# Graph attention layer with relation embeddings and top-2 mixture of experts

A Trainium2 kernel in raw Bass, and a series of changes to it. Each change is traced through the code, then its result is given.

`prepare` normalises 49 tiles of 128 nodes and stores their key, value and query data, and `edge_pass` gathers key and value rows for 261 groups of 768 edges and accumulates attention per destination node. `after_edges` finishes the node update, routes each node to two experts and scatters its row into `dram["xs"]`; `experts` runs 56 blocks of 256 rows through the two expert layers into `dram["ys"]`, and `combine` gathers two rows per node and adds them, weighted, to `x1`. In each phase most of the engines in use run their own `pipeline`: some unrolled leading steps, a `Fori` loop, and any unrolled trailing steps. Buffers rotate by slot, and semaphores order the engines: counters for compute instructions, and one counter per slot for most DMAs. The last tile starts at row 6122, so its first 22 rows repeat rows of the tile before.

## The inputs

The reference program's inputs, by name, type and shape:

~~~text
x: float32 [6250, 256]
src: int32 [200000]
dst: int32 [200000]
edge_type_64: int32 [200000]
L0_gnn_query_emb: float32 [256]
L0_gnn_Wq: float32 [256, 256]
L0_gnn_bq: float32 [256]
L0_gnn_Wk: float32 [256, 256]
L0_gnn_bk: float32 [256]
L0_gnn_Wv: float32 [256, 256]
L0_gnn_bv: float32 [256]
L0_gnn_rel_w: float32 [64, 64]
L0_gnn_Wo: float32 [256, 256]
L0_gnn_bo: float32 [256]
L0_gnn_gamma: float32 [256]
L0_gnn_beta: float32 [256]
L0_ffn_Wr: float32 [256, 8]
L0_ffn_br: float32 [8]
L0_ffn_ln_g: float32 [8, 256]
L0_ffn_ln_b: float32 [8, 256]
L0_ffn_W1: float32 [8, 256, 1024]
L0_ffn_b1: float32 [8, 1024]
L0_ffn_W2: float32 [8, 1024, 256]
L0_ffn_b2: float32 [8, 256]
~~~

## The kernel

This version passes the check below. Parts that the changes do not touch are left out, as marked.

~~~python
from contextlib import ExitStack
import numpy as np
import concourse.bass as bass
from concourse import mybir
from concourse.alu_op_type import AluOpType as ALU
ACT = mybir.ActivationFunctionType
AX = mybir.AxisListType
F32 = mybir.dt.float32
BF16 = mybir.dt.bfloat16
I32 = mybir.dt.int32
U32 = mybir.dt.uint32
P = 128
N, D = 6250, 256
H, HD = 4, 64
DC = D // P
E = 200000
NREL = 64
W = P // H
TG = 6
G = TG * P
NG = -(-E // G)
GH = G // 2
CW = HD + 1
KVW = D + H * CW
NT = -(-N // P)
LAST = N - P
QW = N + W + 22
AR = 50 * P
NX, FF = 8, 1024
FC = FF // P
BT = 256
CAP = N + BT + 22
NB = (2 * N - NX) // BT + NX
BPE = -(-N // BT)
EPS = 1e-5
BIG = 1e30
FLOOR = -1e28
SCALE = HD ** -0.5
class Tile:
    def __init__(self, t, slot, rnd, live, first):
        self.t, self.slot, self.rnd, self.live, self.first = t, slot, rnd, live, first
def pipeline(eng, n, lo, hi, unroll, warm, step):
    def at(s_static, r, k, base):
        def T(off):
            if r is None:
                t = s_static - off
                return Tile(t, t % unroll, t // unroll, 0 <= t < n, t)
            c = base + k - off
            return Tile(r * unroll + c, c % unroll, r + c // unroll, True, c)
        return T
    loops = (n + lo - warm) // unroll if lo < 0 else (n - warm) // unroll
    for s in range(lo, warm):
        step(at(s, None, 0, 0))
    with eng.Fori(0, loops) as r:
        for k in range(unroll):
            step(at(None, r, k, warm))
    for s in range(warm + loops * unroll, n + hi):
        step(at(s, None, 0, 0))
def hold(eng, sem, value):
    eng.wait_ge(sem, value)
    eng.nop(nofuse=True)
def lay_constants():
# ... lines 63 to 73 left out
    inwin = (p % W).astype(np.float32)[:, None]
    isfirst = ((p % W) == 0).astype(np.float32)[:, None]
    before = (p[:, None] < q[None, :]).astype(np.float32)
    parts = dict(ident=ident, first=first, pen=pen, before=before, ones=np.ones((P, P), np.float32),
                 match=match, inwin=inwin, isfirst=isfirst,
                 eps=np.full((P, 1), EPS, np.float32),
                 iota8=np.tile(np.arange(NX, dtype=np.float32), (P, 1)),
                 cap8=np.tile(np.arange(NX, dtype=np.float32) * CAP, (P, 1)),
                 lastrows=(p >= P - (N - (NT - 1) * P)).astype(np.float32)[:, None],
                 fills=np.tile(np.arange(BPE, dtype=np.float32) * BT, (P, 1)),
                 nospare=np.zeros((P, 2), np.float32),
                 spare=np.where((p < P - (N - (NT - 1) * P))[:, None], NX * CAP + p[:, None] + [0, P],
                                0).astype(np.float32),
                 steps=np.tile(np.arange(NB, dtype=np.float32), (P, 1)))
    at, cols = {}, 0
    for name, a in parts.items():
# ... lines 90 to 92 left out
CONSTS, CAT = lay_constants()
def edge_pass(nc, ctx, cst, QT, kv_dram, src_dram, featx_dram, feat_t_dram, agg_dram, bases, flag, penc, relT):
    def sb(name, shape, dt=F32):
        return ctx.enter_context(nc.sbuf_tensor(name, shape, dt))
    def sem(name):
        return ctx.enter_context(nc.semaphore(name))
    R = 3
    NR = NREL + W + 2
# ... lines 101 to 113 left out
    psK = ctx.enter_context(nc.psum_tensor("psK", [P, 2, 512], F32))
    psD = ctx.enter_context(nc.psum_tensor("psD", [P, 2, 512], F32))
    psP = ctx.enter_context(nc.psum_tensor("psP", [P, 2, 512], F32))
    psA = ctx.enter_context(nc.psum_tensor("psA", [P, 512], F32))
    psX = ctx.enter_context(nc.psum_tensor("psX", [P, 512], F32))
    MX, MC, MM, NM, AL = (slice(i, i + 1) for i in range(5))
# ... lines 120 to 140 left out
    LO, HI, WARM = -1, 2, 6
    with nc.Block() as blk:
        @blk.sync
        def _(sp):
            def step(T):
                g = T(0)
                if g.live:
                    if g.first >= R:
                        hold(sp, s_kv[g.slot], g.rnd * (16 * TG))
                    sp.dma_start(idx[g.slot][:, :], src_dram[bass.ds(g.t, 1)].rearrange("a (p t) -> (a p) t", t=TG)
                                 ).then_inc(s_idx[g.slot], 16)
                    if g.first >= R:
                        hold(sp, s_oh, g.t - (R - 1))
                    sp.dma_start(rows[g.slot][0:NREL, :],
                                 feat_t_dram[bass.ds(g.t, 1)].to_broadcast([NREL, G])).then_inc(s_rows[g.slot], 16)
                    sp.dma_start(rows[g.slot][NREL:NR, :],
                                 featx_dram[bass.ds(g.t, 1)].to_broadcast([W + 2, G])).then_inc(s_rows[g.slot], 16)
                o = T(5)
                if o.live:
                    base = sp.value_load(bases[0:1, bass.ds(o.t, 1)], min_val=0, max_val=N - 1)
                    if o.first >= 1:
                        b = T(6)
                        hold(sp, s_out[b.slot], (b.rnd + 1) * (16 * H))
                    hold(sp, s_acc, o.t + 1)
                    for h in range(H):
                        sp.dma_start(agg_dram[bass.ds(base, W), h, :], acc[o.slot][h * W:(h + 1) * W, :]
                                     ).then_inc(s_out[o.slot], 16)
            pipeline(sp, NG, 0, 6, R, WARM, step)
            for i in range(R):
                sp.wait_ge(s_out[i], (NG // R) * 16 * H)
        @blk.gpsimd
        def _(pool):
            def step(T):
                g = T(0)
                if g.live:
                    if g.first >= R:
                        pool.wait_ge(s_agg, g.t - (R - 1))
                    hold(pool, s_idx[g.slot], (g.rnd + 1) * 16)
                    for t in range(TG):
                        pool.indirect_dma_start(
                            out=kv[g.slot][:, t, :], out_offset=None, in_=kv_dram[:, :],
                            in_offset=bass.IndirectOffsetOnAxis(ap=idx[g.slot][:, t:t + 1], axis=0),
                        ).then_inc(s_kv[g.slot], 16)
            pipeline(pool, NG, 0, 0, R, WARM, step)
        @blk.scalar
        def _(act):
            act.preload_act_table(ACT.Exp)
            act.wait_ge(s_init, 3)
            def step(T):
# ... lines 190 to 204 left out
                if c.live:
                    if c.first >= R:
                        act.wait_ge(s_agg, c.t - (R - 1))
                    for j, (lo, hi) in enumerate(((0, 4), (4, TG))):
                        act.wait_ge(s_pp, c.t * 2 + j + 1)
                        act.copy(probT[c.slot][:, lo:hi, :].rearrange("p t q -> p (t q)"),
                                 psP[:, j, 0:(hi - lo) * P]).then_inc(s_pT, 1)
                g = T(0)
                if g.live:
# ... lines 214 to 227 left out
        def _(dve):
# ... lines 229 to 235 left out
            def step(T):
                g = T(0)
                if g.live:
                    sm = small[g.slot]
                    dve.wait_ge(s_d, g.t + 1)
                    dve.tensor_reduce(sm[:, MX], psD[:, :, 0:GH], AX.XY, ALU.max).then_inc(s_m, 1)
                    dve.wait_ge(s_m, g.t * 3 + 1)
                    dve.wait_ge(s_x, g.t * 2 + 2)
                    dve.scalar_tensor_tensor(out=sm[:, MM], in0=sm[:, MX], scalar=FLOOR, in1=sm[:, MC],
                                             op0=ALU.max, op1=ALU.max).then_inc(s_m, 1)
                    dve.wait_ge(s_m, g.t * 3 + 2)
                    dve.tensor_scalar(sm[:, NM], sm[:, MM], -SCALE, None, ALU.mult).then_inc(s_m, 1)
                a = T(-1)
                if a.live:
                    if a.first >= R:
                        dve.wait_ge(s_agg, a.t - (R - 1))
                    dve.tensor_scalar(carry[a.slot][:, :], cst("first"), flag[:, bass.ds(a.t, 1)], None,
                                      ALU.mult).then_inc(s_carry, 1)
                    dve.wait_ge(s_rows[a.slot], (a.rnd + 1) * 32)
                    if a.first >= R:
                        dve.wait_ge(s_d, a.t - (R - 1))
# ... lines 257 to 259 left out
                if c.live:
                    dve.wait_ge(s_cas, c.t + 1)
                    if c.first >= R:
                        dve.wait_ge(s_out[c.slot], c.rnd * (16 * H))
                    dve.tensor_tensor(acc[c.slot][:, :], psA[:, 0:CW], carried[c.slot][:, :],
                                      ALU.add).then_inc(s_acc, 1)
# ... lines 266 to 278 left out
        def _(pe):
            pe.wait_ge(s_init, 3)
            def step(T):
# ... lines 282 to 320 left out
                if a.live:
                    pe.wait_ge(s_kv[a.slot], (a.rnd + 1) * (16 * TG))
                    for j in range(4):
                        half, third = j % 2, j // 2
# ... lines 325 to 337 left out
                        mm = pe.matmul(psX[0:NREL, P:2 * P], relT, qblock[a.slot][:, b, :],
                                       start=b == 0, stop=b == DC - 1)
                    mm.then_inc(s_px, 1)
            pipeline(pe, NG, LO, HI, R, WARM, step)
def node_rows(t):
    return min(t * P, LAST) if isinstance(t, int) else t * P
def own_rows(t):
    lo = NT * P - N if isinstance(t, int) and t == NT - 1 else 0
    return lo, bass.ds(node_rows(t) + lo, P - lo)
def prepare(nc, ctx, cst, io, dram, QT, bases, flag, penc, relT):
    def sb(name, shape, dt=F32):
        return ctx.enter_context(nc.sbuf_tensor(name, shape, dt))
    def sem(name):
        return ctx.enter_context(nc.semaphore(name))
    R = 2
    xin = [sb(f"p_x{i}", [P, D]) for i in range(R)]
    xn = [sb(f"p_xn{i}", [P, D]) for i in range(R)]
    enh = [sb(f"p_enh{i}", [P, D]) for i in range(R)]
    enhT = [sb(f"p_enhT{i}", [P, DC, P]) for i in range(R)]
# ... lines 357 to 373 left out
    psT = ctx.enter_context(nc.psum_tensor("p_psT", [P, 512], F32))
    psKV = [ctx.enter_context(nc.psum_tensor(f"p_psKV{i}", [P, 512], F32)) for i in range(R)]
    psQ = [ctx.enter_context(nc.psum_tensor(f"p_psQ{i}", [P, 512], F32)) for i in range(R)]
    psQT = ctx.enter_context(nc.psum_tensor("p_psQT", [P, 512], F32))
# ... lines 378 to 397 left out
    NSRC = NG * G
    with nc.Block() as blk:
        @blk.sync
        def _(sp):
            for a in range(DC):
                rowsl = slice(a * P, (a + 1) * P)
                sp.dma_start(wkv[:, a, 0:D], io["Wk"][rowsl, :]).then_inc(s_w, 16)
                sp.dma_start(wkv[:, a, D:2 * D], io["Wv"][rowsl, :]).then_inc(s_w, 16)
                sp.dma_start(wq[:, a, :], io["Wq"][rowsl, :]).then_inc(s_w, 16)
            for j, name in enumerate(("bq", "bk", "bv")):
                sp.dma_start(bias[:, j, :], io[name].rearrange("(a d) -> a d", a=1).to_broadcast([P, D])
                             ).then_inc(s_w, 16)
            sp.dma_start(qe[:, :], io["query"].rearrange("(a d) -> a d", a=1).to_broadcast([P, D])
                         ).then_inc(s_w, 16)
            for b in range(2):
                sp.dma_start(relraw[:, b * HD:(b + 1) * HD], io["rel"]).then_inc(s_w, 16)
            with nc.allow_non_contiguous_dma("the first edge's node of each group"):
                sp.dma_start(bases[0:1, :], io["dst"].rearrange("(a e) -> a e", a=1)[:, 0:E:G]).then_inc(s_w, 16)
            def step(T):
                g = T(0)
                if g.live:
                    r0 = node_rows(g.t)
                    if g.first >= R:
                        hold(sp, s_ln, g.t * 5 - 5 * (R - 1) - 1)
                    sp.dma_start(xin[g.slot][:, :], io["x"][bass.ds(r0, P), :]).then_inc(s_x[g.slot], 16)
                o = T(2)
                if o.live:
                    lo, r = own_rows(o.t)
                    hold(sp, s_ln, o.t * 5 + 5)
                    sp.dma_start(dram["xn"][r, :], xn[o.slot][lo:P, :]).then_inc(s_st[o.slot], 16)
                    hold(sp, s_ev, o.t * 3 + 3)
                    sp.dma_start(dram["kv"][r, :], kvrow[o.slot][lo:P, :]).then_inc(s_st[o.slot], 16)
            pipeline(sp, NT, 0, 2, R, 4, step)
            for i in range(R):
                sp.wait_ge(s_st[i], 32 * len(range(i, NT, R)))
            sp.wait_ge(s_f, 32 * len(chunks))
            sp.wait_ge(s_z, 16 * (10 + 2 + 2))
        @blk.gpsimd
        def _(pool):
            pool.memset(zero[:, :], 0.0).then_inc(s_zero, 1)
            for c, (g0, n) in enumerate(chunks):
                whole = min(n, full - g0)
                for j, name in enumerate(("dst", "etype")):
                    if whole < n:
                        pool.memset(edge[j][:, :], 0 if j else 1000000).then_inc(s_zero, 1)
                        pool.wait_ge(s_zero, 2 + j)
                    pool.dma_start(edge[j][0:whole, :],
                                   io[name][g0 * G:(g0 + whole) * G].rearrange("(g e) -> g e", e=G)
                                   ).then_inc(s_e[j], 16)
                    if whole < n:
                        pool.dma_start(edge[j][whole:n, 0:tail],
                                       io[name][full * G:E].rearrange("(a e) -> a e", a=1)).then_inc(s_e[j], 16)
                pool.wait_ge(s_set, 2 + 4 * (c + 1))
                pool.dma_start(dram["featx"][g0:g0 + n, :], feat[0][0:n, :]).then_inc(s_f, 16)
                pool.dma_start(dram["featt"][g0:g0 + n, :], feat[1][0:n, :]).then_inc(s_f, 16)
            pool.wait_ge(s_zero, 1)
            pool.dma_start(dram["src"].rearrange("g e -> (g e)")[0:E].rearrange("(a b) -> a b", b=1250),
                           io["src"].rearrange("(a b) -> a b", b=1250)).then_inc(s_z, 16)
            pool.dma_start(dram["src"].rearrange("g e -> (g e)")[E:NSRC].rearrange("(a b) -> a b", a=1),
                           zero[0:1, 0:NSRC - E].bitcast(I32)).then_inc(s_z, 16)
            for j in range(10):
                pool.dma_start(dram["agg"][j * 5 * P:(j + 1) * 5 * P].rearrange("(p a) h c -> p (a h c)", a=5),
                               zero[:, :]).then_inc(s_z, 16)
            for j in range(2):
                pool.dma_start(dram["xs"][NX * CAP + 2 * P * j:NX * CAP + 2 * P * (j + 1)].rearrange(
                    "(p a) c -> p (a c)", a=2), zero[:, 0:2 * D]).then_inc(s_z, 16)
        @blk.scalar
        def _(act):
            act.preload_act_table(ACT.Sqrt)
            def step(T):
                g = T(0)
                if g.live:
                    act.wait_ge(s_ln, g.t * 5 + 2)
                    act.activation(stat[g.slot][:, 8:9], stat[g.slot][:, 7:8], ACT.Sqrt, bias=cst("eps")
                                   ).then_inc(s_sd, 1)
                    act.wait_ge(s_t, g.t + 1)
                    act.copy(enhT[g.slot][:, :, :].rearrange("p a q -> p (a q)"), psT[:, 0:D]).then_inc(s_eT, 1)
                c = T(1)
                if c.live:
                    act.wait_ge(s_tq, c.t + 1)
                    act.copy(QT[:, :, bass.ds(node_rows(c.t), P)],
                             psQT[:, 0:D].rearrange("p (a q) -> p a q", a=DC)).then_inc(s_qT, 1)
            pipeline(act, NT, 0, 1, R, 4, step)
        @blk.vector
        def _(dve):
            count = [0]
            def link(ins):
                count[0] += 1
                ins.then_inc(s_set, 1)
                dve.wait_ge(s_set, count[0])
# ... lines 488 to 515 left out
            def step(T):
                g = T(0)
                if g.live:
                    st = stat[g.slot]
                    dve.wait_ge(s_x[g.slot], (g.rnd + 1) * 16)
                    dve.bn_stats(st[:, 0:6], xin[g.slot][:, :]).then_inc(s_ln, 1)
                    hold(dve, s_ln, g.t * 5 + 1)
                    dve.bn_aggr(st[:, 6:8], st[:, 0:6]).then_inc(s_ln, 1)
                c = T(1)
                if c.live:
                    dve.wait_ge(s_mm, c.t + 1)
                    if c.first >= R:
                        dve.wait_ge(s_st[c.slot], c.rnd * 32)
                    kvr = kvrow[c.slot]
                    dve.tensor_tensor(kvr[:, 0:D], psKV[c.slot][:, 0:D], bias[:, 1, :], ALU.add).then_inc(s_ev, 1)
# ... lines 531 to 537 left out
                if g.live:
# ... lines 539 to 541 left out
                    if g.first >= R:
                        dve.wait_ge(s_st[g.slot], g.rnd * 32)
                    dve.tensor_scalar(xn[g.slot][:, :], xin[g.slot][:, :], st[:, 6:7], st[:, 9:10],
                                      ALU.subtract, ALU.mult).then_inc(s_ln, 1)
                    dve.wait_ge(s_ln, g.t * 5 + 4)
                    if g.first >= R:
                        dve.wait_ge(s_t, g.t - (R - 1))
                    dve.tensor_tensor(enh[g.slot][:, :], xn[g.slot][:, :], qe01[:, :], ALU.add).then_inc(s_ln, 1)
            pipeline(dve, NT, 0, 1, R, 4, step)
        @blk.tensor
# ... lines 552 to 586 left out
def after_edges(nc, ctx, cst, io, dram, slots, gap, rows, ints):
    def sb(name, shape, dt=F32):
        return ctx.enter_context(nc.sbuf_tensor(name, shape, dt))
    def sem(name):
        return ctx.enter_context(nc.semaphore(name))
    R = 2
# ... lines 593 to 608 left out
    wo = sb("n_wo", [P, DC, D])
    wr = sb("n_wr", [P, DC, NX])
    vec = sb("n_vec", [P, 3, D])
    br = sb("n_br", [P, NX])
    run = sb("n_run", [P, NX])
    zero = sb("n_zero", [P, 2 * D])
    places = sb("n_places", [P, NT, 2])
    beyond = sb("n_beyond", [P, 2 * NT, NX])
    shift = sb("n_shift", [P, 2 * NT])
    bl = sb("n_bl", [P, 8, NX])
    blk_gt = sb("n_gt", [P, NX, BPE])
    blk_ge = sb("n_ge", [1, NB, NX])
    blk_gn = sb("n_gn", [1, NB, NX])
    blk_r = sb("n_r", [1, 6, NB])
    psM = ctx.enter_context(nc.psum_tensor("n_psM", [P, 512], F32))
    psO = ctx.enter_context(nc.psum_tensor("n_psO", [P, 512], F32))
    psH = ctx.enter_context(nc.psum_tensor("n_psH", [P, 512], F32))
    psL = ctx.enter_context(nc.psum_tensor("n_psL", [P, 512], F32))
    psR = ctx.enter_context(nc.psum_tensor("n_psR", [P, 512], F32))
# ... lines 628 to 639 left out
    VK = 42
    with nc.Block() as blk:
        @blk.sync
        def _(sp):
# ... lines 644 to 646 left out
            for j, name in enumerate(("bo", "gamma", "beta")):
                sp.dma_start(vec[:, j, :], io[name].rearrange("(a d) -> a d", a=1).to_broadcast([P, D])
                             ).then_inc(s_w, 16)
            sp.dma_start(br[:, :], io["br"].rearrange("(a d) -> a d", a=1).to_broadcast([P, NX])).then_inc(s_w, 16)
            def step(T):
                g = T(0)
                if g.live:
# ... lines 654 to 656 left out
                    sp.dma_start(ins["agg"][g.slot][:, :], dram["agg"][r0].rearrange("n h c -> n (h c)")
                                 ).then_inc(s_in[g.slot], 16)
                    sp.dma_start(ins["v"][g.slot][:, :], dram["kv"][r0, D:KVW]).then_inc(s_in[g.slot], 16)
                    sp.dma_start(ins["xn"][g.slot][:, :], dram["xn"][r0, :]).then_inc(s_in[g.slot], 16)
                    sp.dma_start(ins["x"][g.slot][:, :], io["x"][r0, :]).then_inc(s_in[g.slot], 16)
                o = T(1)
                if o.live:
                    hold(sp, s_v, o.t * VK + V_X1)
                    lo, r = own_rows(o.t)
                    sp.dma_start(dram["x1"][r, :], x1[o.slot][lo:P, :]
                                 ).then_inc(s_x1[o.slot], 16)
            pipeline(sp, NT, 0, 1, R, 2, step)
            for i in range(R):
                sp.wait_ge(s_x1[i], 16 * len(range(i, NT, R)))
                sp.wait_ge(s_sc[i], 32 * len(range(i, NT, R)))
            sp.wait_ge(s_end, 1)
            for e in range(NX):
                n = sp.value_load(ints[0:1, e:e + 1], min_val=0, max_val=N)
                sp.dma_start(dram["xs"][bass.ds(n + e * CAP, BT), :].rearrange("(p a) c -> p (a c)", a=2),
                             zero[:, :]).then_inc(s_tail, 16)
            sp.wait_ge(s_tail, 16 * NX)
        @blk.gpsimd
        def _(pool):
            def step(T):
                g = T(0)
                if g.live:
                    hold(pool, s_v, g.t * VK + VK)
                    for k in range(2):
                        pool.indirect_dma_start(
                            out=dram["xs"][:, :], out_offset=bass.IndirectOffsetOnAxis(ap=slot[g.slot][:, k:k + 1],
                                                                                      axis=0),
                            in_=x2[g.slot][:, :], in_offset=None).then_inc(s_sc[g.slot], 16)
            pipeline(pool, NT, 0, 0, R, 2, step)
        @blk.scalar
        def _(act):
            act.preload_act_table(ACT.Sqrt)
            def step(T):
                g = T(0)
                if g.live:
                    act.wait_ge(s_pe, g.t * 5 + 1)
                    act.copy(msgT[g.slot][:, :, :].rearrange("p a q -> p (a q)"), psM[:, 0:D]).then_inc(s_mT, 1)
                    for j in range(3):
                        if j == 2:
                            act.wait_ge(s_pe, g.t * 5 + 3)
                            act.copy(h2T[g.slot][:, :, :].rearrange("p a q -> p (a q)"), psH[:, 0:D]
                                     ).then_inc(s_mT, 1)
                        act.wait_ge(s_v, g.t * VK + V_MV[j])
                        act.activation(st[g.slot][:, j, 8:9], st[g.slot][:, j, 7:8], ACT.Sqrt, bias=cst("eps")
                                       ).then_inc(s_sd, 1)
            pipeline(act, NT, 0, 0, R, 2, step)
        @blk.vector
        def _(dve):
            dve.memset(zero[:, :], 0.0).then_inc(s_z, 1)
            dve.memset(run[:, :], 0.0).then_inc(s_z, 1)
            dve.wait_ge(s_z, 2)
            dve.wait_ge(s_w, 16 * 8)
            def step(T):
# ... lines 714 to 718 left out
                def link(ins, alone=False):
                    n[0] += 1
                    ins.then_inc(s_v, 1)
                    if alone:
                        hold(dve, s_v, g.t * VK + n[0])
                    else:
                        dve.wait_ge(s_v, g.t * VK + n[0])
# ... lines 726 to 728 left out
                wide = lambda a: a.unsqueeze(2).to_broadcast([P, H, HD])
                dve.wait_ge(s_in[i], (g.rnd + 1) * 64)
                link(dve.tensor_scalar(den[i][:, 0, :], agg[:, :, HD], 0.0, None, ALU.is_equal))
                link(dve.tensor_tensor(den[i][:, 1, :], den[i][:, 0, :], agg[:, :, HD], ALU.add))
# ... lines 733 to 752 left out
                if g.first >= R:
                    dve.wait_ge(s_x1[i], g.rnd * 16)
                link(dve.tensor_tensor(x1[i][:, :], ya[i][:, :], ins["x"][i][:, :], ALU.add))
                assert n[0] == V_X1, n
                norm(1, h2[i][:, :], x1[i][:, :])
                assert n[0] == V_H2
                if g.first >= R:
                    dve.wait_ge(s_sc[i], g.rnd * 32)
                norm(2, x2[i][:, :], h2[i][:, :])
                r = rt[i]
# ... lines 763 to 777 left out
                link(dve.tensor_tensor(r[:, 9, :], psR[:, 0:NX], r[:, 8, :], ALU.add))
                link(dve.tensor_tensor(run[:, :], run[:, :], psR[:, NX:2 * NX], ALU.add))
                for k in range(2):
                    link(dve.tensor_tensor(r[:, 10 + k, :], r[:, 9, :], r[:, 5 + k, :], ALU.mult))
                link(dve.tensor_reduce(r[:, 2, 0:2], r[:, 10:12, :], AX.X, ALU.add))
                link(dve.tensor_tensor(r[:, 2, 2:4], r[:, 2, 0:2], cst("spare" if last else "nospare"), ALU.add))
                link(dve.tensor_copy(places[:, bass.ds(g.t, 1), :].rearrange("p a k -> p (a k)"), r[:, 2, 2:4]))
                link(dve.tensor_copy(slot[i][:, :], r[:, 2, 2:4]))
                assert n[0] == VK, n
            pipeline(dve, NT, 0, 0, R, 2, step)
            c = [1]
            def link(ins):
                c[0] += 1
                ins.then_inc(s_end, 1)
                dve.wait_ge(s_end, c[0])
            dve.tensor_copy(ints[0:1, 0:NX], run[0:1, :]).then_inc(s_end, 1)
            dve.wait_ge(s_end, 1)
            steps = cst("steps")[0:1, :]
            link(dve.tensor_tensor(blk_gt[:, :, :], run[:, :].unsqueeze(2).to_broadcast([P, NX, BPE]),
                                   cst("fills").unsqueeze(1).to_broadcast([P, NX, BPE]), ALU.is_gt))
            link(dve.tensor_reduce(bl[:, 0, :], blk_gt[:, :, :], AX.X, ALU.add))
            link(dve.tensor_scalar(bl[:, 2, :], bl[:, 0, :], float(BT), float(-CAP), ALU.mult, ALU.add))
            flat = places[:, :, :].rearrange("p t k -> p (t k)")
            link(dve.tensor_tensor(beyond[:, :, 0:NX - 1], flat.unsqueeze(2).to_broadcast([P, 2 * NT, NX - 1]),
                                   cst("cap8")[:, 1:NX].unsqueeze(1).to_broadcast([P, 2 * NT, NX - 1]), ALU.is_ge))
            link(dve.tensor_tensor(beyond[:, :, 0:NX - 1], beyond[:, :, 0:NX - 1],
                                   bl[:, 2:3, 0:NX - 1].to_broadcast([P, 2 * NT, NX - 1]), ALU.mult))
            link(dve.tensor_reduce(shift[:, :], beyond[:, :, 0:NX - 1], AX.X, ALU.add))
            link(dve.tensor_tensor(flat, flat, shift[:, :], ALU.add))
            link(dve.tensor_scalar(slots[:, :, :].rearrange("p t k -> p (t k)"), flat, float(NB * BT - 1), None,
                                   ALU.min))
            link(dve.tensor_tensor_scan(bl[0:1, 1, :], cst("ones")[0:1, 0:NX], bl[0:1, 0, :], 0.0, ALU.mult, ALU.add))
            link(dve.tensor_tensor(blk_ge[0:1], steps.unsqueeze(2).to_broadcast([1, NB, NX]),
                                   bl[0:1, 1:2, :].to_broadcast([1, NB, NX]), ALU.is_ge))
            link(dve.tensor_tensor(blk_gn[0:1], blk_ge[0:1], bl[0:1, 0:1, :].to_broadcast([1, NB, NX]), ALU.mult))
            link(dve.tensor_reduce(blk_r[0:1, 1, :], blk_ge[0:1], AX.X, ALU.add))
            link(dve.tensor_reduce(blk_r[0:1, 2, :], blk_gn[0:1], AX.X, ALU.add))
            link(dve.tensor_tensor(blk_r[0:1, 3, :], steps, blk_r[0:1, 2, :], ALU.subtract))
            link(dve.tensor_scalar(blk_r[0:1, 4, :], blk_r[0:1, 3, :], float(BT), None, ALU.mult))
            link(dve.tensor_scalar(blk_r[0:1, 5, :], blk_r[0:1, 1, :], float(CAP), None, ALU.mult))
# ... lines 818 to 821 left out
        def _(pe):
            pe.wait_ge(s_w, 16 * 8)
            def step(T):
                g = T(0)
                if not g.live:
                    return
                i = g.slot
                pe.wait_ge(s_v, g.t * VK + V_MSG)
                if g.first >= 1:
                    pe.wait_ge(s_mT, g.t * 2)
                for a in range(DC):
                    mm = pe.transpose(psM[:, a * P:(a + 1) * P], msg[i][:, a * P:(a + 1) * P], ident)
                mm.then_inc(s_pe, 1)
                pe.wait_ge(s_mT, g.t * 2 + 1)
                for a in range(DC):
                    mm = pe.matmul(psO[:, 0:D], msgT[i][:, a, :], wo[:, a, :], start=a == 0, stop=a == DC - 1)
                mm.then_inc(s_pe, 1)
                pe.wait_ge(s_v, g.t * VK + V_H2)
                for a in range(DC):
                    mm = pe.transpose(psH[:, a * P:(a + 1) * P], h2[i][:, a * P:(a + 1) * P], ident)
                mm.then_inc(s_pe, 1)
                pe.wait_ge(s_mT, g.t * 2 + 2)
                for a in range(DC):
                    mm = pe.matmul(psL[:, 0:NX], h2T[i][:, a, :], wr[:, a, :], start=a == 0, stop=a == DC - 1)
                mm.then_inc(s_pe, 1)
                pe.wait_ge(s_v, g.t * VK + V_C)
                pe.matmul(psR[:, 0:NX], cst("before"), rt[i][:, 7, :], start=True, stop=True)
                pe.matmul(psR[:, NX:2 * NX], cst("ones"), rt[i][:, 7, :], start=True, stop=True).then_inc(s_pe, 1)
            pipeline(pe, NT, 0, 0, R, 2, step)
V_MSG, V_X1, V_H2, V_C = 6, 15, 19, 33
V_MV = (10, 17, 21)
def experts(nc, ctx, cst, io, dram, rows):
    def sb(name, shape, dt=F32):
        return ctx.enter_context(nc.sbuf_tensor(name, shape, dt))
    def sem(name):
        return ctx.enter_context(nc.semaphore(name))
    R = 2
    A = BT // P
# ... lines 860 to 870 left out
    psT = ctx.enter_context(nc.psum_tensor("f_psT", [P, 512], F32))
    psH = ctx.enter_context(nc.psum_tensor("f_psH", [P, 4, 512], F32))
    psY = ctx.enter_context(nc.psum_tensor("f_psY", [P, A, 512], F32))
# ... lines 874 to 885 left out
    with nc.Block() as blk:
        @blk.sync
        def _(sp):
            sp.dma_start(lnraw[0:NX, :], io["ln_g"]).then_inc(s_c, 16)
            sp.dma_start(lnraw[NX:2 * NX, :], io["ln_b"]).then_inc(s_c, 16)
            sp.dma_start(b1raw[:, :], io["b1"].rearrange("e (c p) -> (e c) p", p=P)).then_inc(s_c, 16)
            sp.dma_start(b2[:, :], io["b2"].rearrange("(a e) d -> a (e d)", a=1).to_broadcast([P, NX * D])
                         ).then_inc(s_c, 16)
            def step(T):
                g = T(0)
                if g.live:
                    e = sp.value_load(rows[0:1, bass.ds(g.t, 1)], min_val=0, max_val=NX - 1)
                    r0 = sp.value_load(rows[0:1, bass.ds(g.t + NB, 1)], min_val=0, max_val=NX * CAP + BT)
                    if g.first >= R:
                        hold(sp, s_p, g.t * A - A * (R - 1))
                    sp.dma_start(xs[g.slot][:, :, :], dram["xs"][bass.ds(r0, BT), :].rearrange(
                        "(a p) c -> p a c", p=P)).then_inc(s_w[g.slot], 16)
                    sp.dma_start(w1[g.slot][:, :, :], io["W1"][bass.ds(e, 1)].rearrange(
                        "e (a p) f -> p (e a) f", p=P)).then_inc(s_w[g.slot], 16)
                    sp.dma_start(w2[g.slot][:, :, :], io["W2"][bass.ds(e, 1)].rearrange(
                        "e (c p) d -> p (e c) d", p=P)).then_inc(s_w[g.slot], 16)
                o = T(1)
                if o.live:
                    hold(sp, s_e, o.t * A + A)
                    sp.dma_start(dram["ys"][bass.ds(o.t * BT, BT), :].rearrange("(a p) c -> p a c", p=P), y[o.slot][:, :, :]
                                 ).then_inc(s_y[o.slot], 16)
            pipeline(sp, NB, 0, 1, R, 2, step)
            for i in range(R):
                sp.wait_ge(s_y[i], 16 * len(range(i, NB, R)))
        @blk.scalar
        def _(act):
            act.preload_act_table(ACT.Gelu)
            act.wait_ge(s_cv, 2)
            def step(T):
                g = T(0)
                e = act.value_load(rows[0:1, bass.ds(g.t, 1)], min_val=0, max_val=NX - 1)
                for c in range(FC):
                    act.wait_ge(s_h, g.t * FC + c + 1)
                    if c == 0 and g.first >= 1:
                        act.wait_ge(s_p, g.t * A)
                    act.activation(hT[:, c, :], psH[:, c % 4, 0:BT], ACT.Gelu,
                                   bias=b1[:, bass.ds(e * FC + c, 1)]).then_inc(s_g, 1)
            pipeline(act, NB, 0, 0, R, 2, step)
        @blk.vector
        def _(dve):
            dve.wait_ge(s_cp, 2)
            dve.tensor_copy(ln[:, :, :], psT[:, 0:DC * 2 * NX].rearrange("p (a e) -> p a e", a=DC)).then_inc(s_cv, 1)
            dve.tensor_copy(b1[:, :], psY[:, 0, 0:NX * FC]).then_inc(s_cv, 1)
            dve.wait_ge(s_cv, 2)
            dve.wait_ge(s_c, 64)
            def step(T):
                g = T(0)
                if g.live:
                    e = dve.value_load(rows[0:1, bass.ds(g.t, 1)], min_val=0, max_val=NX - 1)
                    dve.wait_ge(s_t, g.t + 1)
                    if g.first >= R:
                        dve.wait_ge(s_h, g.t * FC - FC * (R - 1))
                    for a in range(DC):
                        dve.tensor_scalar(xT[g.slot][:, a, :], psT[:, a * BT:(a + 1) * BT],
                                          ln[:, a, bass.ds(e, 1)], ln[:, a, bass.ds(e + NX, 1)],
                                          ALU.mult, ALU.add).then_inc(s_xT, 1)
                c = T(1)
                if c.live:
                    e1 = dve.value_load(rows[0:1, bass.ds(c.t, 1)], min_val=0, max_val=NX - 1)
                    if c.first >= R:
                        dve.wait_ge(s_y[c.slot], c.rnd * 16)
                    for a in range(A):
                        dve.wait_ge(s_p, c.t * A + a + 1)
                        dve.tensor_tensor(y[c.slot][:, a, :], psY[:, a, 0:D], b2[:, bass.ds(e1 * D, D)], ALU.add
                                          ).then_inc(s_e, 1)
            pipeline(dve, NB, 0, 1, R, 2, step)
        @blk.tensor
        def _(pe):
            pe.wait_ge(s_c, 64)
            for a in range(DC):
                mm = pe.transpose(psT[:, a * 2 * NX:(a + 1) * 2 * NX], lnraw[:, a * P:(a + 1) * P],
                                  ident[0:2 * NX, 0:2 * NX])
# ... lines 963 to 965 left out
            def step(T):
                g = T(0)
                if g.live:
                    pe.wait_ge(s_w[g.slot], (g.rnd + 1) * 48)
                    if g.first >= 1:
                        pe.wait_ge(s_xT, g.t * DC)
# ... lines 972 to 987 left out
                if g.live:
                    pe.wait_ge(s_xT, g.t * DC + DC)
                    for f in range(FC):
                        if g.first >= 1 or f >= 4:
                            pe.wait_ge(s_g, g.t * FC + f - 3)
                        for a in range(DC):
                            mm = pe.matmul(psH[:, f % 4, 0:BT], w1[g.slot][:, a, f * P:(f + 1) * P],
                                           xT[g.slot][:, a, :], start=a == 0, stop=a == DC - 1)
                        mm.then_inc(s_h, 1)
            pipeline(pe, NB, 0, 1, R, 2, step)
def combine(nc, ctx, cst, dram, out, slots, gap):
    def sb(name, shape, dt=F32):
        return ctx.enter_context(nc.sbuf_tensor(name, shape, dt))
    def sem(name):
        return ctx.enter_context(nc.semaphore(name))
    R = 3
# ... lines 1004 to 1013 left out
    s_s = sem("cs_s")
    s_i = sem("cs_i")
    s_y = [sem(f"cs_y{i}") for i in range(R)]
    s_x = [sem(f"cs_x{i}") for i in range(R)]
    s_v = sem("cs_v")
    s_o = [sem(f"cs_o{i}") for i in range(R)]
    with nc.Block() as blk:
        @blk.scalar
        def _(act):
            act.activation(ex[:, :], gap[:, :], ACT.Exp).then_inc(s_e, 1)
        @blk.vector
        def _(dve):
            dve.wait_ge(s_e, 1)
            dve.tensor_scalar(sm[:, :], ex[:, :], 1.0, None, ALU.add).then_inc(s_s, 1)
            dve.wait_ge(s_s, 1)
            dve.reciprocal(wa[:, :], sm[:, :]).then_inc(s_s, 1)
            dve.wait_ge(s_s, 2)
            dve.tensor_tensor(wb[:, :], wa[:, :], ex[:, :], ALU.mult).then_inc(s_s, 1)
            dve.wait_ge(s_s, 3)
            def step(T):
                g = T(0)
                if g.live:
                    if g.first >= R:
                        dve.wait_ge(s_y[g.slot], g.rnd * 32)
                    dve.tensor_copy(idx[g.slot][:, :], slots[:, bass.ds(g.t, 1), :].rearrange("p a k -> p (a k)")
                                    ).then_inc(s_i, 1)
                c = T(2)
                if c.live:
                    i = c.slot
                    dve.wait_ge(s_y[i], (c.rnd + 1) * 32)
                    dve.wait_ge(s_x[i], (c.rnd + 1) * 16)
                    dve.scalar_tensor_tensor(out=one[i][:, :], in0=yy[i][:, 0, :], scalar=wa[:, bass.ds(c.t, 1)],
                                             in1=x1[i][:, :], op0=ALU.mult, op1=ALU.add).then_inc(s_v, 1)
                    dve.wait_ge(s_v, c.t * 2 + 1)
                    if c.first >= R:
                        dve.wait_ge(s_o[i], c.rnd * 16)
                    dve.scalar_tensor_tensor(out=two[i][:, :], in0=yy[i][:, 1, :], scalar=wb[:, bass.ds(c.t, 1)],
                                             in1=one[i][:, :], op0=ALU.mult, op1=ALU.add).then_inc(s_v, 1)
            pipeline(dve, NT, 0, 2, R, 6, step)
        @blk.gpsimd
        def _(pool):
            def step(T):
                g = T(0)
                if g.first >= R:
                    hold(pool, s_v, g.t * 2 - 2 * (R - 1))
                hold(pool, s_i, g.t + 1)
                for k in range(2):
                    pool.indirect_dma_start(out=yy[g.slot][:, k, :], out_offset=None, in_=dram["ys"][:, :],
                                            in_offset=bass.IndirectOffsetOnAxis(ap=idx[g.slot][:, k:k + 1], axis=0)
                                            ).then_inc(s_y[g.slot], 16)
            pipeline(pool, NT, 0, 0, R, 6, step)
        @blk.sync
        def _(sp):
            def step(T):
                g = T(0)
                if g.live:
                    if g.first >= R:
                        hold(sp, s_v, g.t * 2 - 2 * (R - 1))
                    sp.dma_start(x1[g.slot][:, :], dram["x1"][bass.ds(node_rows(g.t), P), :]).then_inc(s_x[g.slot], 16)
                o = T(2)
                if o.live:
                    hold(sp, s_v, o.t * 2 + 2)
                    lo, r = own_rows(o.t)
                    sp.dma_start(out[r, :], two[o.slot][lo:P, :]
                                 ).then_inc(s_o[o.slot], 16)
            pipeline(sp, NT, 0, 2, R, 6, step)
            for i in range(R):
                sp.wait_ge(s_o[i], 16 * len(range(i, NT, R)))
def build(nc, io, out):
    dram = {name: nc.dram_tensor(f"d_{name}", shape, dt, kind="Internal").ap() for name, shape, dt in (
        ("kv", (N, KVW), F32), ("xn", (N, D), F32), ("x1", (N, D), F32), ("src", (NG, G), I32),
        ("featx", (NG, G), BF16), ("featt", (NG, G), BF16), ("agg", (AR, H, CW), F32),
        ("xs", (NX * CAP + 2 * BT, D), F32), ("ys", (NB * BT, D), F32))}
    with ExitStack() as whole:
        def sb(name, shape, dt=F32):
            return whole.enter_context(nc.sbuf_tensor(name, shape, dt))
        consts = sb("consts", list(CONSTS.shape))
        slots = sb("slots", [P, NT, 2], I32)
        gap = sb("gap", [P, NT])
        rows = sb("rows", [1, 2 * NB], I32)
        ints = sb("ints", [1, NX], I32)
        loaded = whole.enter_context(nc.semaphore("loaded"))
        def cst(name):
            return consts[:, CAT[name][0]:CAT[name][1]]
        with nc.Block() as blk:
            @blk.sync
            def _(sp):
                sp.dma_start(consts[:, :], io["consts"]).then_inc(loaded, 16)
                sp.wait_ge(loaded, 16)
        with ExitStack() as ctx:
            def sb1(name, shape, dt=F32):
                return ctx.enter_context(nc.sbuf_tensor(name, shape, dt))
            QT = sb1("QT", [P, DC, QW])
# ... lines 1107 to 1121 left out
INPUTS = dict(x="x", src="src", dst="dst", etype="edge_type_64", query="L0_gnn_query_emb", Wq="L0_gnn_Wq",
# ... lines 1123 to 1126 left out
def kernel(**inputs):
# ... lines 1128 to 1135 left out
    io = {name[3:]: nc.dram_tensor(name, a.shape, _mybir.dt.from_np(a.dtype), kind="ExternalInput").ap()
          for name, a in arrays.items()}
    out = nc.dram_tensor("out_0", (N, D), F32, kind="ExternalOutput").ap()
# ... lines 1139 to 1142 left out
~~~

## The check

Each version is built for the chip and then run in the instruction-level simulator with its race detector on. The run must end, and the outputs must be finite and agree with the reference within bounds. A version can fail by a data race (a PSUM bank conflict among them), a semaphore race, a deadlock, NaN or inf, wrong values, a read of memory that it has not written, or a refusal by the build. The simulator fills memory that was never written with NaN and refuses most reads of bytes that still belong to an earlier tile.

## Change 1, to the kernel above

~~~diff
--- before.py
+++ after.py
@@ -31,7 +31,6 @@
 BT = 256
 CAP = N + BT + 22
 NB = (2 * N - NX) // BT + NX
-BPE = -(-N // BT)
 EPS = 1e-5
 BIG = 1e30
 FLOOR = -1e28
@@ -80,7 +79,6 @@
                  iota8=np.tile(np.arange(NX, dtype=np.float32), (P, 1)),
                  cap8=np.tile(np.arange(NX, dtype=np.float32) * CAP, (P, 1)),
                  lastrows=(p >= P - (N - (NT - 1) * P)).astype(np.float32)[:, None],
-                 fills=np.tile(np.arange(BPE, dtype=np.float32) * BT, (P, 1)),
                  nospare=np.zeros((P, 2), np.float32),
                  spare=np.where((p < P - (N - (NT - 1) * P))[:, None], NX * CAP + p[:, None] + [0, P],
                                 0).astype(np.float32),
@@ -431,7 +429,7 @@
             for i in range(R):
                 sp.wait_ge(s_st[i], 32 * len(range(i, NT, R)))
             sp.wait_ge(s_f, 32 * len(chunks))
-            sp.wait_ge(s_z, 16 * (10 + 2 + 2))
+            sp.wait_ge(s_z, 16 * (10 + 2 + 4))
         @blk.gpsimd
         def _(pool):
             pool.memset(zero[:, :], 0.0).then_inc(s_zero, 1)
@@ -458,9 +456,10 @@
             for j in range(10):
                 pool.dma_start(dram["agg"][j * 5 * P:(j + 1) * 5 * P].rearrange("(p a) h c -> p (a h c)", a=5),
                                zero[:, :]).then_inc(s_z, 16)
-            for j in range(2):
-                pool.dma_start(dram["xs"][NX * CAP + 2 * P * j:NX * CAP + 2 * P * (j + 1)].rearrange(
-                    "(p a) c -> p (a c)", a=2), zero[:, 0:2 * D]).then_inc(s_z, 16)
+            for name in ("xs", "ys"):
+                for j in range(2):
+                    pool.dma_start(dram[name][NX * CAP + 2 * P * j:NX * CAP + 2 * P * (j + 1)].rearrange(
+                        "(p a) c -> p (a c)", a=2), zero[:, 0:2 * D]).then_inc(s_z, 16)
         @blk.scalar
         def _(act):
             act.preload_act_table(ACT.Sqrt)
@@ -612,11 +611,8 @@
     br = sb("n_br", [P, NX])
     run = sb("n_run", [P, NX])
     zero = sb("n_zero", [P, 2 * D])
-    places = sb("n_places", [P, NT, 2])
-    beyond = sb("n_beyond", [P, 2 * NT, NX])
-    shift = sb("n_shift", [P, 2 * NT])
-    bl = sb("n_bl", [P, 8, NX])
-    blk_gt = sb("n_gt", [P, NX, BPE])
+    bl = sb("n_bl", [1, 8, NX])
+    blk_gt = sb("n_gt", [1, NX, 25])
     blk_ge = sb("n_ge", [1, NB, NX])
     blk_gn = sb("n_gn", [1, NB, NX])
     blk_r = sb("n_r", [1, 6, NB])
@@ -781,7 +777,7 @@
                     link(dve.tensor_tensor(r[:, 10 + k, :], r[:, 9, :], r[:, 5 + k, :], ALU.mult))
                 link(dve.tensor_reduce(r[:, 2, 0:2], r[:, 10:12, :], AX.X, ALU.add))
                 link(dve.tensor_tensor(r[:, 2, 2:4], r[:, 2, 0:2], cst("spare" if last else "nospare"), ALU.add))
-                link(dve.tensor_copy(places[:, bass.ds(g.t, 1), :].rearrange("p a k -> p (a k)"), r[:, 2, 2:4]))
+                link(dve.tensor_copy(slots[:, bass.ds(g.t, 1), :].rearrange("p a k -> p (a k)"), r[:, 2, 2:4]))
                 link(dve.tensor_copy(slot[i][:, :], r[:, 2, 2:4]))
                 assert n[0] == VK, n
             pipeline(dve, NT, 0, 0, R, 2, step)
@@ -793,19 +789,10 @@
             dve.tensor_copy(ints[0:1, 0:NX], run[0:1, :]).then_inc(s_end, 1)
             dve.wait_ge(s_end, 1)
             steps = cst("steps")[0:1, :]
-            link(dve.tensor_tensor(blk_gt[:, :, :], run[:, :].unsqueeze(2).to_broadcast([P, NX, BPE]),
-                                   cst("fills").unsqueeze(1).to_broadcast([P, NX, BPE]), ALU.is_gt))
-            link(dve.tensor_reduce(bl[:, 0, :], blk_gt[:, :, :], AX.X, ALU.add))
-            link(dve.tensor_scalar(bl[:, 2, :], bl[:, 0, :], float(BT), float(-CAP), ALU.mult, ALU.add))
-            flat = places[:, :, :].rearrange("p t k -> p (t k)")
-            link(dve.tensor_tensor(beyond[:, :, 0:NX - 1], flat.unsqueeze(2).to_broadcast([P, 2 * NT, NX - 1]),
-                                   cst("cap8")[:, 1:NX].unsqueeze(1).to_broadcast([P, 2 * NT, NX - 1]), ALU.is_ge))
-            link(dve.tensor_tensor(beyond[:, :, 0:NX - 1], beyond[:, :, 0:NX - 1],
-                                   bl[:, 2:3, 0:NX - 1].to_broadcast([P, 2 * NT, NX - 1]), ALU.mult))
-            link(dve.tensor_reduce(shift[:, :], beyond[:, :, 0:NX - 1], AX.X, ALU.add))
-            link(dve.tensor_tensor(flat, flat, shift[:, :], ALU.add))
-            link(dve.tensor_scalar(slots[:, :, :].rearrange("p t k -> p (t k)"), flat, float(NB * BT - 1), None,
-                                   ALU.min))
+            link(dve.tensor_scalar(blk_r[0:1, 0, :], steps, float(BT), None, ALU.mult))
+            link(dve.tensor_tensor(blk_gt[0:1], run[0:1, :].unsqueeze(2).to_broadcast([1, NX, 25]),
+                                   blk_r[0:1, 0:1, 0:25].to_broadcast([1, NX, 25]), ALU.is_gt))
+            link(dve.tensor_reduce(bl[0:1, 0, :], blk_gt[0:1], AX.X, ALU.add))
             link(dve.tensor_tensor_scan(bl[0:1, 1, :], cst("ones")[0:1, 0:NX], bl[0:1, 0, :], 0.0, ALU.mult, ALU.add))
             link(dve.tensor_tensor(blk_ge[0:1], steps.unsqueeze(2).to_broadcast([1, NB, NX]),
                                    bl[0:1, 1:2, :].to_broadcast([1, NB, NX]), ALU.is_ge))
@@ -906,8 +893,12 @@
                         "e (c p) d -> p (e c) d", p=P)).then_inc(s_w[g.slot], 16)
                 o = T(1)
                 if o.live:
+                    r1 = sp.value_load(rows[0:1, bass.ds(o.t + NB, 1)], min_val=0, max_val=NX * CAP + BT)
+                    if o.first >= 1:
+                        b = T(2)
+                        hold(sp, s_y[b.slot], (b.rnd + 1) * 16)
                     hold(sp, s_e, o.t * A + A)
-                    sp.dma_start(dram["ys"][bass.ds(o.t * BT, BT), :].rearrange("(a p) c -> p a c", p=P), y[o.slot][:, :, :]
+                    sp.dma_start(dram["ys"][bass.ds(r1, BT), :].rearrange("(a p) c -> p a c", p=P), y[o.slot][:, :, :]
                                  ).then_inc(s_y[o.slot], 16)
             pipeline(sp, NB, 0, 1, R, 2, step)
             for i in range(R):
@@ -1017,6 +1008,7 @@
     s_x = [sem(f"cs_x{i}") for i in range(R)]
     s_v = sem("cs_v")
     s_o = [sem(f"cs_o{i}") for i in range(R)]
+    skip = NT * P - N
     with nc.Block() as blk:
         @blk.scalar
         def _(act):
@@ -1083,7 +1075,7 @@
     dram = {name: nc.dram_tensor(f"d_{name}", shape, dt, kind="Internal").ap() for name, shape, dt in (
         ("kv", (N, KVW), F32), ("xn", (N, D), F32), ("x1", (N, D), F32), ("src", (NG, G), I32),
         ("featx", (NG, G), BF16), ("featt", (NG, G), BF16), ("agg", (AR, H, CW), F32),
-        ("xs", (NX * CAP + 2 * BT, D), F32), ("ys", (NB * BT, D), F32))}
+        ("xs", (NX * CAP + 2 * BT, D), F32), ("ys", (NX * CAP + 2 * BT, D), F32))}
     with ExitStack() as whole:
         def sb(name, shape, dt=F32):
             return whole.enter_context(nc.sbuf_tensor(name, shape, dt))
~~~

The change lays `dram["ys"]` out like `dram["xs"]`, one CAP-row region per expert, copies slot numbers unshifted into `slots`, and makes each block's store wait for the previous one. Two things are to be checked: whether the hold on `s_y[b.slot]` orders every pair of `ys` stores that can overlap, and whether every row that `combine` gathers through `slots` has been written with that token's result.

`pipeline(sp, NB, 0, 1, R, 2, step)` runs NB = 56 blocks with R = 2, and store t adds 16 to `s_y[o.slot]`, slot t % 2. From block 1 on, `b = T(2)` is block t - 1. In the loop, step (r, k) stores block 2r + k + 1 once slot k holds 16(r + 1), which block 2r + k completes; block 55 waits for 28 * 16 in slot 0. The Trainium skill's page "DMA: Bandwidth & Descriptors" states that the full increment means the data has landed, so each store to `ys` follows the one before it.

`slots` and `slot[i]` copy the same `r[:, 2, 2:4]`, so a token's gather row is its scatter row in `xs`. A block's load and store both take their row from `rows` entry t + NB. An expert fills at most 25 blocks, 6400 rows, below CAP = 6528, and 12500 assignments fill at most 56 blocks. The last tile's 22 repeated rows point to spare rows, which `prepare` zeroes in `ys`; its 16 DMAs match `16 * (10 + 2 + 4)`.

Verdict: it passes the check.

Result: the version passed the check.

## Change 2, on top of change 1

This one passes the check and is taken as given; a later change starts from it.

~~~diff
--- before.py
+++ after.py
@@ -1065,8 +1065,8 @@
                 o = T(2)
                 if o.live:
                     hold(sp, s_v, o.t * 2 + 2)
-                    lo, r = own_rows(o.t)
-                    sp.dma_start(out[r, :], two[o.slot][lo:P, :]
+                    lo = skip if isinstance(o.t, int) and o.t == NT - 1 else 0
+                    sp.dma_start(out[bass.ds(node_rows(o.t) + lo, P - lo), :], two[o.slot][lo:P, :]
                                  ).then_inc(s_o[o.slot], 16)
             pipeline(sp, NT, 0, 2, R, 6, step)
             for i in range(R):
~~~

## Change 3, to the kernel above

~~~diff
--- before.py
+++ after.py
@@ -909,7 +909,7 @@
                     hold(sp, s_e, o.t * A + A)
                     sp.dma_start(dram["ys"][bass.ds(o.t * BT, BT), :].rearrange("(a p) c -> p a c", p=P), y[o.slot][:, :, :]
                                  ).then_inc(s_y[o.slot], 16)
-            pipeline(sp, NB, 0, 1, R, 2, step)
+            pipeline(sp, NB, 0, 2, R, 5, step)
             for i in range(R):
                 sp.wait_ge(s_y[i], 16 * len(range(i, NB, R)))
         @blk.scalar
@@ -925,7 +925,7 @@
                         act.wait_ge(s_p, g.t * A)
                     act.activation(hT[:, c, :], psH[:, c % 4, 0:BT], ACT.Gelu,
                                    bias=b1[:, bass.ds(e * FC + c, 1)]).then_inc(s_g, 1)
-            pipeline(act, NB, 0, 0, R, 2, step)
+            pipeline(act, NB, 0, 0, R, 5, step)
         @blk.vector
         def _(dve):
             dve.wait_ge(s_cp, 2)
~~~

The change gives the `sp` and `act` pipelines in `experts` five unrolled leading steps in place of two, and `sp` one more step at the end. Two things are to be checked: whether `sp` and `act` handle each of the NB blocks exactly once, with no live work past the last, and whether their slots, rounds and waits still match the counts that `dve` and `pe` produce with the old split.

With NB = 56, R = 2 and five leading steps, `loops` is (56 - 5) // 2 = 25. The loop covers steps 5 to 54 and the tail starts at 55. `act` ends there, so its 56 steps take blocks 0 to 55 although it tests no `live`. `sp` adds steps 56 and 57: at 56 only the store of block 55 is live, and at 57 neither block 57 nor block 56 is.

In the loop c is 5 + k for the load and 4 + k for the store. Slot `c % unroll` and round `r + c // unroll` equal t % 2 and t // 2 for t = 2r + c, the numbering `dve` and `pe` reach from c = 2 + k and 1 + k. Load t holds `s_p` at 2t - 2, blocks through t - 2; store t holds `s_e` at 2t + 2. `dve` skips its `s_y` wait on odd loop blocks, but `pe` needs load t, queued behind store t - 2; the Trainium skill's page "DMA: Bandwidth & Descriptors" says that within one queue of one engine a later completion means the earlier read is over, here that of `y`.

Verdict: it passes the check.

Result: the version passed the check.

## Change 4, to the kernel above

~~~diff
--- before.py
+++ after.py
@@ -953,7 +953,7 @@
                         dve.wait_ge(s_p, c.t * A + a + 1)
                         dve.tensor_tensor(y[c.slot][:, a, :], psY[:, a, 0:D], b2[:, bass.ds(e1 * D, D)], ALU.add
                                           ).then_inc(s_e, 1)
-            pipeline(dve, NB, 0, 1, R, 2, step)
+            pipeline(dve, NB, 0, 1, R, 5, step)
         @blk.tensor
         def _(pe):
             pe.wait_ge(s_c, 64)
@@ -994,7 +994,7 @@
                             mm = pe.matmul(psH[:, f % 4, 0:BT], w1[g.slot][:, a, f * P:(f + 1) * P],
                                            xT[g.slot][:, a, :], start=a == 0, stop=a == DC - 1)
                         mm.then_inc(s_h, 1)
-            pipeline(pe, NB, 0, 1, R, 2, step)
+            pipeline(pe, NB, 0, 1, R, 5, step)
 def combine(nc, ctx, cst, dram, out, slots, gap):
     def sb(name, shape, dt=F32):
         return ctx.enter_context(nc.sbuf_tensor(name, shape, dt))
~~~

The change gives the `dve` and `pe` pipelines in `experts` five unrolled leading steps in place of two, while `sp` and `act` keep two. Two things are to be checked: whether the `first` guards in the loop give `dve` a satisfiable wait on `s_y` before each reuse of `y`, and whether `psT`, `psH` and `psY` are still handed over in block order across the new loop boundaries.

In `dve`, `c = T(1)` has `first` 4 + k in the new loop, so `if c.first >= R:` always holds and block t waits for `s_y[c.slot]` at 16(t // 2), one store per earlier block of that slot. The newest is store t - 2, issued at `sp` step t - 1. Before it, load t - 1 holds `s_p` at 2t - 4, blocks through t - 3, and the store holds `s_e` at 2t - 2, the adds through block t - 2. `dve` has made those adds, each after its `s_p`, before it reaches block t, so nothing waits back on block t.

Steps run 0 to 4, then 25 * 2 loop steps 5 to 54, then 55 and 56: blocks 0 to 55 in order. For `psT`, `pe` waits for `s_xT` at 2t and `dve` for `s_t` at t + 1. For `psH`, chunk f waits for `s_g` at 8t + f - 3, the activation four chunks back on the same bank. For `psY`, `dve` waits for `s_p` at 2t + a + 1. Each count depends on the block number alone, and the printed `g.first` guards are true throughout the loop.

Verdict: it passes the check.

Result: the version passed the check.

## Change 5, on top of change 2

~~~diff
--- before.py
+++ after.py
@@ -339,9 +339,6 @@
             pipeline(pe, NG, LO, HI, R, WARM, step)
 def node_rows(t):
     return min(t * P, LAST) if isinstance(t, int) else t * P
-def own_rows(t):
-    lo = NT * P - N if isinstance(t, int) and t == NT - 1 else 0
-    return lo, bass.ds(node_rows(t) + lo, P - lo)
 def prepare(nc, ctx, cst, io, dram, QT, bases, flag, penc, relT):
     def sb(name, shape, dt=F32):
         return ctx.enter_context(nc.sbuf_tensor(name, shape, dt))
@@ -420,11 +417,11 @@
                     sp.dma_start(xin[g.slot][:, :], io["x"][bass.ds(r0, P), :]).then_inc(s_x[g.slot], 16)
                 o = T(2)
                 if o.live:
-                    lo, r = own_rows(o.t)
+                    r0 = node_rows(o.t)
                     hold(sp, s_ln, o.t * 5 + 5)
-                    sp.dma_start(dram["xn"][r, :], xn[o.slot][lo:P, :]).then_inc(s_st[o.slot], 16)
+                    sp.dma_start(dram["xn"][bass.ds(r0, P), :], xn[o.slot][:, :]).then_inc(s_st[o.slot], 16)
                     hold(sp, s_ev, o.t * 3 + 3)
-                    sp.dma_start(dram["kv"][r, :], kvrow[o.slot][lo:P, :]).then_inc(s_st[o.slot], 16)
+                    sp.dma_start(dram["kv"][bass.ds(r0, P), :], kvrow[o.slot][:, :]).then_inc(s_st[o.slot], 16)
             pipeline(sp, NT, 0, 2, R, 4, step)
             for i in range(R):
                 sp.wait_ge(s_st[i], 32 * len(range(i, NT, R)))
@@ -658,8 +655,7 @@
                 o = T(1)
                 if o.live:
                     hold(sp, s_v, o.t * VK + V_X1)
-                    lo, r = own_rows(o.t)
-                    sp.dma_start(dram["x1"][r, :], x1[o.slot][lo:P, :]
+                    sp.dma_start(dram["x1"][bass.ds(node_rows(o.t), P), :], x1[o.slot][:, :]
                                  ).then_inc(s_x1[o.slot], 16)
             pipeline(sp, NT, 0, 1, R, 2, step)
             for i in range(R):
~~~

The change removes `own_rows`, so the last tile's stores to `dram["xn"]`, `dram["kv"]` and `dram["x1"]` cover all P rows, including rows that the tile before also stores. Two things are to be checked: whether the two stores to each shared row are ordered by a completed wait, and whether both tiles hold the same values for those rows in `xn`, `kvrow` and `x1`.

In `prepare`, `node_rows` gives 6016 for tile 47 and min(6144, 6122) = 6122 for tile 48, so both stores now write rows 6122 to 6143 of `dram["xn"]`. `sp` issues them at steps 49 and 50. Before the second it holds `s_ln` at 48 * 5 + 5 = 245, counts made by `dve`. For tile 48 `dve` waited for `s_st[0]` at 24 * 32, stores through tile 46. On `s_st[1]` its last wait is 23 * 32, stores through tile 45. The wait that covers tile 47 stands after `pipeline`. The Trainium skill's page "DMA: Bandwidth & Descriptors" states that the same queue does not order two writes.

Partition 106 + j of tile 47 and partition j of tile 48 load the same row of `io["x"]` and normalise it by the same per-partition operations, so on a chip `xn` ends with the same bytes; the detector's rule is what breaks. The stores to `kv` and `x1` overlap in the same rows, but `kv` follows `xn` in the step and `after_edges` runs after `prepare`. The two `xn` writes meet first, unordered.

Verdict: it fails with a data race.

Result: the version failed with a data race.

~~~text
RaceCondition: Single-core race (core 0)
WRITE(d_xn) without proper synchronization with prior op WRITE(d_xn) that updates ps_st1 to 752, but this WRITE only waited on ps_st1 >= 736. Both are SDMA packets (numbered per (queue, engine) ring, over the whole run, in the order their producers registered them): prior is packets on HWDGE queue of SP (qSPDynamicHW) engines 0,1,2,3,4,5,6,7,8,9,10,11,12,13,14,15 (#157 on engine 0); current is packets on HWDGE queue of SP (qSPDynamicHW) engines 0,1,2,3,4,5,6,7,8,9,10,11,12,13,14,15 (#159 on engine 0): the two DMAs spray these bytes over their engines differently (or the simulator does not know [cut]
[cut]
~~~

## Change 6, on top of change 1

~~~diff
--- before.py
+++ after.py
@@ -658,8 +658,7 @@
                 o = T(1)
                 if o.live:
                     hold(sp, s_v, o.t * VK + V_X1)
-                    lo, r = own_rows(o.t)
-                    sp.dma_start(dram["x1"][r, :], x1[o.slot][lo:P, :]
+                    sp.dma_start(dram["x1"][bass.ds(node_rows(o.t), P), :], x1[o.slot][:, :]
                                  ).then_inc(s_x1[o.slot], 16)
             pipeline(sp, NT, 0, 1, R, 2, step)
             for i in range(R):
@@ -1008,7 +1007,6 @@
     s_x = [sem(f"cs_x{i}") for i in range(R)]
     s_v = sem("cs_v")
     s_o = [sem(f"cs_o{i}") for i in range(R)]
-    skip = NT * P - N
     with nc.Block() as blk:
         @blk.scalar
         def _(act):
~~~

The change stores all P rows of every tile to `dram["x1"]` in `after_edges`, including rows the last two tiles share, and deletes `skip` from `combine`. Two things are to be checked: whether the last store to `dram["x1"]` is ordered after the store before it on the shared rows, and whether no remaining line of `combine` needs `skip` to choose the rows of `out`.

`pipeline(sp, NT, 0, 1, R, 2, step)` with NT = 49 stores tile 47 at step 48, rows 6016 to 6143, and tile 48 at step 49, rows 6122 to 6249, so 22 rows are written by both. Before the last store `hold(sp, s_v, o.t * VK + V_X1)` asks for 48 * 42 + 15 = 2031 increments of `dve`. For tile 48 `dve` waited for `s_x1[0]` at 24 * 16, stores through tile 46; on `s_x1[1]` its last wait, for tile 47, is 23 * 16, stores through tile 45. The wait that covers tile 47's own store stands after `pipeline`. Both stores go through one queue, where the earlier write may land after the later one. Both name the same nodes, so a chip would hold the same row either way; the detector's rule is what breaks.

In `combine` the output store takes `lo, r = own_rows(o.t)` and writes `out[r, :]`. `own_rows` computes `NT * P - N` itself, so `skip` chose no row of `out`. The shared rows of `dram["x1"]` are written twice without an order.

Verdict: it fails with a data race.

Result: the version failed with a data race.

~~~text
RaceCondition: Single-core race (core 0)
WRITE(d_x1) without proper synchronization with prior op WRITE(d_x1) that updates ns_x11 to 384, but this WRITE only waited on ns_x11 >= 368. Both are SDMA packets (numbered per (queue, engine) ring, over the whole run, in the order their producers registered them): prior is packets on HWDGE queue of SP (qSPDynamicHW) engines 0,1,2,3,4,5,6,7,8,9,10,11,12,13,14,15 (#2239 on engine 0); current is packets on HWDGE queue of SP (qSPDynamicHW) engines 0,1,2,3,4,5,6,7,8,9,10,11,12,13,14,15 (#2240 on engine 0): the two DMAs spray these bytes over their engines differently (or the simulator does not kn [cut]
[cut]
~~~
